# A change to a kernel

A Trainium2 kernel in raw Bass. Each change is traced through the code before it is run; then its result is given, and at the end why.

## The inputs

From the reference program:

~~~python
kernel_name = 'mk_flamingo_gated_d1_seqx_r4_1cbab5'
~~~

The reference program's inputs, by name, type and shape:

~~~text
x: float32 [2, 1024, 256]
ctx_1024: float32 [2, 64, 256]
g_xattn: float32 [1]
g_ffn: float32 [1]
L0_xattn_Wq: float32 [256, 1024]
L0_xattn_Wk: float32 [256, 1024]
L0_xattn_Wv: float32 [256, 1024]
L0_xattn_Wo: float32 [1024, 256]
L0_xattn_bo: float32 [256]
L0_ffn_gate_w: float32 [256, 8]
L0_ffn_w1: float32 [8, 256, 1024]
L0_ffn_b1: float32 [8, 1024]
L0_ffn_w2: float32 [8, 1024, 256]
L0_ffn_b2: float32 [8, 256]
~~~

## The kernel

This version passes the check below. Parts that the changes do not touch are left out, as marked.

~~~python
import concourse.bass as bass
from concourse import mybir
from contextlib import ExitStack
def gated_cross_attention_moe_kernel(nc, x, xT, ctx_tokens, g_xattn, g_ffn, Wq, Wk, Wv, Wo, bo,
                                     gate_w, w1, b1, w2, b2, out):
    f32 = mybir.dt.float32
    f32r = mybir.dt.float32r
    u32 = mybir.dt.uint32
    i32 = mybir.dt.int32
    ALU = mybir.AluOpType
    ACT = mybir.ActivationFunctionType
    AX = mybir.AxisListType.X
    ds = bass.ds
    P = 128
    B, M, D = ctx_tokens.shape
    S = out.shape[0] // B
    HD = 2 * Wv.shape[-1]
    DH = 64
    H = HD // DH
    E, _, F = w1.shape
    TOP = 2
    NT = B * S // P
    TB = S // P
    KD = D // P
# ... lines 25 to 30 stand in the diff
    NQ = B * TOP
    SCALE = DH ** -0.5
    EPS = 1e-5
    LEAD, LAG = 2, 3
    assert 2 * DH == P and 2 * M == P and B * M == P and TOP == 2 and NCH == 2 and KD == 2
    def x_block(b, t0, t1):
        first = next(n for n, (part, u0, u1) in enumerate(_X_BLOCKS) if part == b and u0 <= t0 and t1 <= u1)
        assert _X_BLOCKS[first] == (b, t0, t1)
        start = sum(P * (u1 - u0) * D for _, u0, u1 in _X_BLOCKS[:first])
        return x[start:start + P * (t1 - t0) * D].rearrange("(p t d) -> p t d", p=P, d=D)
    out_rows = out.rearrange("(b p t) d -> p b t d", b=B, t=TB)
    cursor = [(nc.sbuf_base + 63) // 64 * 64]
    def place(name, shape, dtype=f32, at=None):
        size = 4
        for n in shape[1:]:
            size *= n
        offset = cursor[0] if at is None else at[0]
        t = nc.alloc_sbuf_tensor_at(name, shape, dtype, offset=offset)
        (cursor if at is None else at)[0] = offset + (size + 31) // 32 * 32
        return t
    xt = place("xt", [P, NT, D])
    ident = place("ident", [P, P])
    gate_sb = place("gate_sb", [P, KD, E])
    stats1 = place("stats1", [P, NT, 6])
    stats2 = stats1
    mean1 = place("mean1", [P, NT])
    rstd1 = place("rstd1", [P, NT])
    mean2 = place("mean2", [P, NT])
    rstd2 = place("rstd2", [P, NT])
    ve_p = place("ve_p", [P, TB])
    nu_p = place("nu_p", [P, TB])
    ve_x = place("ve_x", [P, NT])
    ve_y = place("ve_y", [P, NT])
    dm = place("dm", [P, TB])
    nu = place("nu", [P, TB])
    gg = place("gg", [1, 2])
    tg_row = place("tg_row", [1, 2])
    tg = place("tg", [P, 2])
    mx = place("mx", [P, 2, H])
    sm = place("sm", [P, 2, H])
    rs = place("rs", [P, 2, H])
    ysum = place("ysum", [P, KD, NT])
    rep = place("rep", [P, KD])
    repb = place("repb", [P, KD, P])
    lg = place("lg", [P, E])
    top = place("top", [P, E])
    gap = place("gap", [P, 2])
    idx = place("idx", [P, B, E], u32)
    idxf = place("idxf", [P, TOP])
    hot = place("hot", [P, TOP, E])
    share = place("share", [P, TOP])
    mix = place("mix", [P, TOP + 1, E])
    b1T = place("b1T", [P, E, NF])
    b2T = place("b2T", [P, E, KD])
    b1m = place("b1m", [P, TOP, NF, E])
    b2m = place("b2m", [P, KD, E])
    ones_row = place("ones_row", [1, P])
    iota = place("iota", [P, E])
    b1sel = place("b1sel", [P, B, TOP, NF])
    b2sel = place("b2sel", [P, B, KD])
    swt = place("swt", [P, NQ])
    bo_rows = place("bo_rows", [M, D])
    warm_w = place("warm_w", [P, P])
    warm = place("warm", [1, 2])
    b2_rows = place("b2_rows", [E, D])
    mixT = place("mixT", [E, P])
    cursor[0] = (cursor[0] + 63) // 64 * 64
    first = [cursor[0]]
    wk_sb = place("wk_sb", [P, KD, HD], at=first)
    wv_sb = place("wv_sb", [P, KD, HD], at=first)
    wo_sb = place("wo_sb", [P, NP, D], at=first)
    wqT = place("wqT", [P, NP, D], at=first)
    kT_sb = place("kT_sb", [P, NP, B, M], at=first)
    vT_sb = place("vT_sb", [P, NP, B, M], at=first)
    ctx_sb = place("ctx_sb", [P, D], at=first)
    ctxT = place("ctxT", [P, KD, P], at=first)
    XT0, XT1 = 6, 14
    raw_home = [cursor[0]]
    xs = [place("xs0", [P, XT1 - XT0, KD, P], at=raw_home)]
    spread = [place("spread0", [P, 2, P, TB - XT0], at=raw_home)]
# ... lines 111 to 140 left out
    sx = place("sx", [P, 2, HM], at=second)
# ... lines 142 to 174 left out
    with stack:
        ps = stack.enter_context(nc.psum_tensor("ps", [P, 8, BANK], f32))
# ... lines 177 to 183 left out
        ld_g, ld_bo, ld_gate, ld_b12 = sem("ld_g"), sem("ld_bo"), sem("ld_gate"), sem("ld_b12")
# ... lines 185 to 197 left out
        scores_done, head_done, max_done, sub_done, exp_done, sum_done, recip_done, mul_done = (
            sem(n) for n in ("scores_done", "head_done", "max_done", "sub_done", "exp_done", "sum_done",
# ... lines 200 to 223 left out
        LOGITS = [2, 7]
# ... lines 225 to 230 left out
        LAST = (NQ - 1) * UNITS - 1
# ... lines 232 to 269 left out
        TILE_HOME = [(2, 0), (2, D), (3, 0), (SPARE, 0)]
        def tile_acc(j):
            bank, c0 = TILE_HOME[j]
            return ps[:, bank, c0:c0 + D]
# ... lines 274 to 301 left out
        def a_part(w, i):
            half, ct, odd = i // 4, i // 2 % 2, i % 2
            return w[:, ct, :].rearrange("p (b u m x) -> p u m b x", b=B, u=4, x=M)[:, 2 * half + odd, :, :, :]
# ... lines 305 to 329 left out
        def _(sp):
# ... lines 331 to 344 left out
            sp.dma_start(bo_rows[:, :], bo.rearrange("(o n) -> o n", o=1).broadcast_to([M, D])).then_inc(ld_bo, 16)
# ... lines 346 to 354 left out
            for i, (t0, t1) in enumerate(SPREAD_PARTS):
# ... lines 356 to 359 left out
                sp.dma_start(spread[i][:, :, :, :].rearrange("p r i t -> p (r i t)"),
                             x_stat[i].rearrange("(o r) i t -> o (r i t)", o=1).broadcast_to([P, 2 * P * (t1 - t0)])).then_inc(stat_in, 16)
# ... lines 362 to 396 left out
        def _(pool):
# ... lines 398 to 402 left out
            for e in range(E):
                last = nc.gpsimd.memset(iota[:, e:e + 1], float(e))
            last.then_inc(rows_ready, 1)
# ... lines 406 to 424 left out
            def step(s, par):
# ... lines 426 to 428 left out
                if active(t) and t < XT0 and t != X_BY_DVE:
                    wait_pos(pool, xT_done, t - 1)
                    tile = xt[:, ds(t, 1), :].rearrange("p o d -> p (o d)")
                    nc.gpsimd.tensor_tensor(xn[:, par, :], tile, mean1[:, ds(t, 1)].broadcast_to([P, D]),
                                            ALU.subtract).then_inc(xc_ready, 1)
                    pool.wait_ge(xc_ready, t + (t < X_BY_DVE))
                    nc.gpsimd.tensor_tensor(xn[:, par, :], xn[:, par, :], rstd1[:, ds(t, 1)].broadcast_to([P, D]),
                                            ALU.mult).then_inc(xn_ready, 1)
                t = s - 1
                if active(t):
                    q = (par - 1) % 2
                    pool.wait_ge(recip_done, t + 1)
                    for half in range(2):
                        hs = slice(half * H // 2, (half + 1) * H // 2)
                        pr = sx[:, q, half * BANK:(half + 1) * BANK].rearrange("p (h m) -> p h m", m=M)
                        nc.gpsimd.tensor_tensor(pr, pr, rs[:, q, hs].unsqueeze(2).broadcast_to([P, H // 2, M]),
# ... lines 445 to 448 left out
                    newton(*X_PARTS[1], rstd1, ve_x, 2)
                    pool.sem_inc(x_rstd, 1)
                if s == 4:
                    newton(*X_PARTS[2], rstd1, ve_x, 3)
                    pool.sem_inc(x_rstd, 1)
            def x_scaled(t):
                i = next(i for i, (t0, t1) in enumerate(SPREAD_PARTS) if t < t1)
                mean, rstd = (spread[i][:, row, :, t - SPREAD_PARTS[i][0]].unsqueeze(1).broadcast_to([P, KD, P])
                              for row in range(2))
                pool.wait_ge(xT_raw, 32)
                pool.wait_ge(stat_in, 16 * (i + 1))
                nc.gpsimd.tensor_tensor(x_raw(t), x_raw(t), mean, ALU.subtract).then_inc(xc_ready, 1)
                pool.wait_ge(xc_ready, t)
                nc.gpsimd.tensor_tensor(x_raw(t), x_raw(t), rstd, ALU.mult).then_inc(xT_ready, 1)
            pool.wait_ge(guess_ready, 1)
            run_steps(step)
        @block.scalar
        def _(act):
            act.dma_start(wk_sb[:, :, 0:HD // 2], Wk[0].rearrange("k p n -> p k n")).then_inc(ld_wk[0], 16)
            act.dma_start(gg[:, 0:1], g_xattn.rearrange("(o n) -> o n", o=1)).then_inc(ld_g, 16)
            act.dma_start(gg[:, 1:2], g_ffn.rearrange("(o n) -> o n", o=1)).then_inc(ld_g, 16)
            def y_high(t, bank, c0, until):
                act.wait_ge(yT_done, until)
                for k in range(KD):
                    last = nc.scalar.activation(yT_hi[:, k, t * P:(t + 1) * P],
                                                ps[:, bank, c0 + k * P:c0 + (k + 1) * P],
                                                ACT.Copy, accum_out=ysum[:, k, t:t + 1])
                last.then_inc(yhi_ready, 1)
            def route(b):
                act.wait_ge(gap_ready, b + 1)
                nc.scalar.activation(gap[:, 1:2], gap[:, 0:1], ACT.Tanh, scale=0.5 / S).then_inc(gap_done, 1)
            def w1_high(half):
                cols = slice(half * F // 2, (half + 1) * F // 2)
                act.wait_ge(staged_half[half], 16)
                nc.scalar.activation(w1_hi[:, :, cols], stage_w1[0][:, :, cols], ACT.Copy).then_inc(w_hi_done, 1)
            def w2_high(half):
                rows = slice(half * NF // 2, (half + 1) * NF // 2)
                act.wait_ge(staged_w2[0], 16)
                act.wait_ge(sel_ready, 1)
                nc.scalar.activation(w2_hi[0][:, rows, :], stage_w2[0][:, rows, :], ACT.Copy,
                                     scale=swt[:, 0:1]).then_inc(w_hi_done, 1)
            act.wait_ge(rows_ready, 1)
            nc.scalar.activation(warm[:, 0:1], ones_row[:, 0:1], ACT.Exp)
            act.wait_ge(ld_g, 32)
            nc.scalar.activation(tg_row[:, :], gg[:, :], ACT.Tanh).then_inc(tanh_done, 1)
            def group(kind, i):
                n = number[(kind, i)]
                bank = ps[:, GRP_BANK[(kind, i)], :]
                if kind in ("kT", "vT"):
                    act.wait_ge(grp_done, n + 1)
                    dst = kT_sb if kind == "kT" else vT_sb
                    nc.scalar.activation(dst[:, 4 * i:4 * i + 4, :, :].rearrange("p m b j -> p (m b j)"), bank, ACT.Copy,
                                         scale=SCALE if kind == "kT" else 1.0).then_inc(grp_act, 1)
                if kind == "A":
                    act.wait_ge(grp_done, n + 1)
                    nc.scalar.activation(a_part(a_hi, i), bank.rearrange("p (m b x) -> p m b x", m=4, b=B),
                                         ACT.Copy).then_inc(grp_hi, 1)
                if kind == "VW":
                    if i % 4 == 0:
                        act.wait_ge(bias_done, i // 4 + 1)
                    else:
                        act.wait_ge(grp_done, n + 1)
                    act.wait_ge(tg_ready, 1)
                    nc.scalar.activation(vw[:, 2 * i:2 * i + 2, 0:D], bank.rearrange("p (m n) -> p m n", m=2),
                                         ACT.Copy, scale=tg[:, 0:1]).then_inc(grp_hi, 1)
            def x_high(t):
                if t < XT0:
                    act.wait_ge(xT_done, t + 1)
                else:
                    act.wait_ge(xT_ready, t - XT0 + 1)
                wait_pos(act, scores_done, t - 1)
                src = ps[:, 7, 0:D].rearrange("p (k i) -> p k i", k=KD) if t < XT0 else x_raw(t)
                nc.scalar.activation(xT_hi[:, t % 2, :, :], src, ACT.Copy).then_inc(xhi_ready, 1)
            group("kT", 0)
            group("kT", 1)
            for g in A0[:7]:
                group(*g)
            x_high(0)
            group(*A0[7])
            group("vT", 0)
# ... lines 529 to 544 stand in the diff
            def step(s, par):
                t = s - 2
                if active(t):
                    for half in range(2):
                        act.wait_ge(pT_done, 2 * t + half + 1)
                        if half == 0:
                            wait_pos(act, out_done, t - 1)
                        nc.scalar.activation(pT_hi[:, par, 4 * half:4 * half + 4, :],
                                             ps[:, 4 + half, :].rearrange("p (m i) -> p m i", m=4),
                                             ACT.Copy).then_inc(phi_ready, 1)
                if s == 2:
                    heads(1)
                t = s - 1
                if active(t) and t >= 2:
                    exp_half(t)
                if s == 1:
                    for g in V0[2:5]:
                        group(*g)
                t = s + 1
                if active(t) and t >= 2:
                    x_high(t)
                if s == 1:
                    group(*V0[5])
                for y in (Y_WITH_X.get(s), Y_AFTER.get(s)):
                    if y is not None:
                        y_high(y, 7, D, y + 1)
                if s == NT - 1:
                    w1_high(0)
                if s == NT:
                    w1_high(1)
                    nc.scalar.activation(warm[:, 1:2], ones_row[:, 0:1], ACT.Gelu)
                if s == NT + 1:
                    w2_high(0)
                if s in LATE:
                    for odd in range(2):
                        group(LATE[s][0], LATE[s][1] + odd)
                if active(s) and s != 1:
                    heads(s)
                if s == ROUTE0:
                    route(0)
            run_steps(step)
            def finish(b, c):
                sum_is_through(act, b, c)
                if b == 0 and c == NCH - 1:
                    act.wait_ge(t_lo_done, 4 * B)
                nc.scalar.activation(oT[:, 0, c * CH:(c + 1) * CH], ps[:, 2 * c, :], ACT.Identity,
                                     bias=b2sel[:, b, 0:1]).then_inc(oT0_ready, 1)
            act.sem_inc(gelu_done, FREE_BANKS)
            def y_high_1(t):
                y_high(t, 6 + t % 2, 0, t + 1)
            def high(n):
                act.wait_ge(gelu_done, n + 1 + FREE_BANKS)
                act.wait_ge(w2_done, n + 1)
                nc.scalar.activation(h_hi[:, n % 4, :], gel[:, n % 4, :], ACT.Copy).then_inc(hhi_by_act, 1)
            def block_high(q, i):
                blk, slot, stage = WX_ORDER[i], q % TOP, stage_of(q)
                act.wait_ge(staged_w1[stage], 32 if q == NQ - 1 else 16)
                if i >= RAW:
                    act.wait_ge(sum_ready, counted(q, i - RAW + 1, SUMS))
                if q == NQ - 1:
                    act.wait_ge(prod_done, products(TURN, 0))
                nc.scalar.activation(wx_hi[slot][:, blk, :], raw_block(stage_w1[stage], blk),
                                     ACT.Copy).then_inc(wx_hi_done, 1)
            def rows_high(q, part):
                slot, stage, rows = q % TOP, stage_of(q), slice((1 - part) * UNITS, (2 - part) * UNITS)
                act.wait_ge(staged_w2[stage], 16 if q == 1 else 16 * q)
                act.wait_ge(w2_done, FREE_SPLITS + NCH * NF * (q - 1))
                nc.scalar.activation(w2_hi[slot][:, rows, :], stage_w2[stage][:, rows, :], ACT.Copy,
                                     scale=swt[:, q:q + 1]).then_inc(w2x_hi_done, 1)
            def differences_high(b, i):
                n = T_ORDER[i]
                act.wait_ge(t_raw, 8 * b + T_STEP[n])
                if b > 0:
                    act.wait_ge(prod_done, products(TURN - 1, {T2: 3, T1: 4, T3: 5, T4: 7}[n]))
                nc.scalar.activation(t_hi[:, n, :], traw[b][:, n, :], ACT.Copy).then_inc(t_hi_done, 1)
            def along_expert_0(n):
                if n in (3, 4):
                    rows_high(1, n - 3)
                if n in Y_AT:
                    y_high_1(Y_AT[n])
# ... lines 625 to 738 left out
        def _(dve):
# ... lines 740 to 765 left out
            stats_of = {}
            def x_stats(i, tiles):
                dve.wait_ge(ld_x[i], 16)
                for t in tiles:
                    nc.vector.bn_stats(stats1[:, t, :], xt[:, t, :]).then_inc(stats_done, 1)
                    stats_at[0] += 1
                    stats_of[t] = stats_at[0]
            def x_norm(i):
                t0, t1 = X_PARTS[i]
                dve.wait_ge(stats_done, stats_of[t1 - 1])
                norm(t0, t1, mean1, rstd1, ve_x, range(4) if i == 0 else (0,))
                dve.sem_inc(guess_ready, 1)
            def group(kind, i):
                n = number[(kind, i)]
                bank = ps[:, GRP_BANK[(kind, i)], :]
                if kind == "ctxT":
                    dve.wait_ge(grp_done, n + 1)
                    nc.vector.tensor_copy(ctxT[:, :, :], bank[:, 0:D].rearrange("p (k i) -> p k i", k=KD)).then_inc(grp_dve, 1)
                if kind == "vT":
                    dve.wait_ge(grp_done, n + 1)
                    nc.vector.tensor_copy(vT_sb[:, 4 * i:4 * i + 4, :, :].rearrange("p m b j -> p (m b j)"),
                                          bank).then_inc(grp_dve, 1)
                if kind == "A":
                    dve.wait_ge(grp_hi, HI_AT[(kind, i)])
                    nc.vector.tensor_tensor(a_part(a_lo, i), bank.rearrange("p (m b x) -> p m b x", m=4, b=B),
                                            as_f32(a_part(a_hi, i)), ALU.subtract).then_inc(grp_dve, 1)
                if kind == "VW":
                    dve.wait_ge(tg_ready, 1)
                    dve.wait_ge(grp_hi, HI_AT[(kind, i)])
                    nc.vector.scalar_tensor_tensor(vw[:, 2 * i:2 * i + 2, D:2 * D],
                                                   bank.rearrange("p (m n) -> p m n", m=2), tg[:, 0:1],
                                                   as_f32(vw[:, 2 * i:2 * i + 2, 0:D]), ALU.mult,
                                                   ALU.subtract).then_inc(grp_dve, 1)
            def out_bias(b):
                dve.wait_ge(ld_bo, 16)
                dve.wait_ge(grp_done, number[("VW", 4 * b)] + 1)
                head0 = ps[0:M, GRP_BANK[("VW", 4 * b)], 0:D]
                nc.vector.tensor_tensor(head0, head0, bo_rows[:, :], ALU.add).then_inc(bias_done, 1)
            def x_low(t):
                q = t % 2
                src = ps[:, 7, 0:D].rearrange("p (k i) -> p k i", k=KD)
                dve.wait_ge(xhi_ready, t + 1)
                nc.vector.tensor_tensor(xT_lo[:, q, :, :], src, as_f32(xT_hi[:, q, :, :]),
                                        ALU.subtract).then_inc(xlo_ready, 1)
            nc.vector.memset(warm_w[:, :], 0.0).then_inc(warm_ready, 1)
            dve.sem_inc(hlo_ready, FREE_GELS)
            group("ctxT", 0)
            x_stats(0, range(0, 2))
            x_stats(1, range(2, TB // 2))
            x_norm(0)
            group(*A0[0])
            dve.wait_ge(tg_spread, 1)
            nc.vector.tensor_copy(tg[:, :], ps[:, 7, 0:2]).then_inc(tg_ready, 1)
            for g in A0[1:6]:
                group(*g)
            x_low(0)
            for g in A0[6:]:
                group(*g)
            x_low(1)
            x_stats(2, range(TB // 2, TB))
            def step(s, par):
                if active(s - LAG):
                    residual(s - LAG)
                    if s != NT + 1:
                        residual_stats(s - LAG)
                if s in (6, 10):
                    y_guess((s - 6) // 4)
                if s == ROUTE0:
                    route_pick(0)
                t = s - 2
                if active(t):
                    for half in range(2):
                        dve.wait_ge(phi_ready, 2 * t + half + 1)
                        nc.vector.tensor_tensor(pT_lo[:, par, 4 * half:4 * half + 4, :],
                                                ps[:, 4 + half, :].rearrange("p (m i) -> p m i", m=4),
                                                as_f32(pT_hi[:, par, 4 * half:4 * half + 4, :]),
                                                ALU.subtract).then_inc(plo_ready, 1)
                if s == NT + 1:
                    residual_stats(s - LAG)
                t = s - 1
# ... lines 846 to 852 stand in the diff
                    wait_pos(dve, mul_done, 2 * (t - 1))
                    nc.vector.reciprocal(rs[:, q, :], sm[:, q, :]).then_inc(recip_done, 1)
                if s + LEAD == X_BY_DVE:
                    x = s + LEAD
                    dve.wait_ge(x_rstd, 1)
                    dve.wait_ge(xT_done, x - 1)
                    nc.vector.tensor_scalar(xn[:, par, :], xt[:, x, :], mean1[:, x:x + 1], rstd1[:, x:x + 1],
                                            ALU.subtract, ALU.mult).then_inc(xn_by_dve, 1)
                if s == 1:
                    for g in V0[2:5]:
                        group(*g)
                t = s + 1
                if active(t) and t >= 2:
                    q = (par + 1) % 2
                    dve.wait_ge(xhi_ready, t + 1)
                    src = ps[:, 7, 0:D].rearrange("p (k i) -> p k i", k=KD) if t < XT0 else x_raw(t)
                    nc.vector.tensor_tensor(xT_lo[:, q, :, :], src, as_f32(xT_hi[:, q, :, :]),
                                            ALU.subtract).then_inc(xlo_ready, 1)
                if s in Y_WITH_X:
                    y_low(Y_WITH_X[s], 7, D, Y_WITH_X[s] + 1)
                t = s
                if active(t):
                    dve.wait_ge(scores_done, t + 1)
                    sc = ps[:, 2 * par:2 * par + 2, :].rearrange("p a (h m) -> p (a h) m", m=M)
                    nc.vector.tensor_reduce(mx[:, par, :], sc, AX, ALU.max, negate=True).then_inc(max_done, 1)
                    if LATE.get(s) == ("VW", 4):
                        out_bias(1)
                t = s
# ... lines 881 to 889 stand in the diff
                if s == 0:
                    group("vT", 1)
                    out_bias(0)
                    x_norm(1)
                if s == 1:
                    group(*V0[5])
                if s in LATE:
                    for odd in range(2):
                        group(LATE[s][0], LATE[s][1] + odd)
                if s in (2, 3):
                    x_stats(3, range(TB + 4 * (s - 2), TB + 4 * (s - 2) + 4))
                if s == 4:
                    x_norm(2)
                if s == 14:
                    y_guess((s - 6) // 4)
                for y in (Y_WITH_X.get(s + 1), Y_AFTER.get(s + 1)):
                    if y is not None:
                        y_tile(y)
                if s == ROUTE0 - 1:
                    route_means(0)
                if s == NT - 1:
                    w1_low_first()
                if s == NT:
                    w1_low(0)
                    route_shares(0)
                if s == NT + 1:
                    w1_low(1)
                    route_mix(0)
                    w2_low(0)
            def residual(t):
                tile = xt[:, ds(t, 1), :].rearrange("p o d -> p (o d)")
                q = t % 2
                dve.wait_ge(out_done, t + 1)
                nc.vector.tensor_tensor(tile, ps[:, 6, q * D:(q + 1) * D], tile, ALU.add).then_inc(x1_done, 1)
            def residual_stats(t):
                dve.wait_ge(x1_done, t + 1)
                nc.vector.bn_stats(stats2[:, t, :], xt[:, t, :]).then_inc(stats_done, 1)
                stats_at[0] += 1
                stats_of[("x1", t)] = stats_at[0]
            def y_guess(i):
                t0, t1 = Y_PARTS[i]
                dve.wait_ge(stats_done, stats_of[("x1", t1 - 1)])
                norm(t0, t1, mean2, rstd2, ve_y, range(4) if i == 3 else (0,))
                dve.sem_inc(guess_ready, 1)
            def y_tile(t):
                dve.wait_ge(y_rstd, t // 4 + 1)
                wait_pos(dve, yT_done, t - 1)
                nc.vector.tensor_scalar(yb[:, t % 2, :], xt[:, t, :], mean2[:, t:t + 1], rstd2[:, t:t + 1],
                                        ALU.subtract, ALU.mult).then_inc(y_ready, 1)
            def y_low(t, bank, c0, until):
                dve.wait_ge(yhi_ready, until)
                nc.vector.tensor_tensor(yT_lo[:, :, t * P:(t + 1) * P],
                                        ps[:, bank, c0:c0 + D].rearrange("p (k i) -> p k i", k=KD),
                                        as_f32(yT_hi[:, :, t * P:(t + 1) * P]), ALU.subtract).then_inc(ylo_ready, 1)
            def route_means(b):
                link(nc.vector.tensor_reduce(rep[:, :], ysum[:, :, b * TB:(b + 1) * TB], AX, ALU.add))
                nc.vector.tensor_copy(repb[:, :, :], rep[:, :].unsqueeze(2).broadcast_to([P, KD, P])).then_inc(rep_ready, 1)
            def route_pick(b):
                dve.wait_ge(logits_done, b + 1)
                link(nc.vector.tensor_copy(lg[:, :], ps[:, LOGITS[b], D:D + E]))
                link(nc.vector.max(top[:, :], lg[:, :]))
                nc.vector.max_index(idx[:, b, :], top[:, :], lg[:, :]).then_inc(idx_ready, 1)
                nc.vector.tensor_tensor(gap[:, 0:1], top[:, 0:1], top[:, 1:2], ALU.subtract).then_inc(gap_ready, 1)
                dve.wait_ge(idx_ready, b + 1)
                link(nc.vector.tensor_copy(idxf[:, :], idx[:, b, 0:TOP]))
                nc.vector.tensor_tensor(hot[:, :, :], iota[:, :].unsqueeze(1).broadcast_to([P, TOP, E]),
                                        idxf[:, :].unsqueeze(2).broadcast_to([P, TOP, E]), ALU.is_equal)
            def route_shares(b):
                sw = swt[:, b * TOP:(b + 1) * TOP]
                dve.wait_ge(gap_done, b + 1)
                if b == 0:
                    dve.wait_ge(ld_b12, 32)
                nc.vector.tensor_scalar(share[:, 0:1], gap[:, 1:2], 0.5, 0.5, ALU.mult, ALU.add)
                link(nc.vector.tensor_scalar(share[:, 1:2], gap[:, 1:2], -0.5, 0.5, ALU.mult, ALU.add))
                nc.vector.tensor_tensor(b1m[:, :, :, :], b1T[:, :, :].rearrange("p e f -> p f e").unsqueeze(1).broadcast_to([P, TOP, NF, E]),
                                        hot[:, :, :].unsqueeze(2).broadcast_to([P, TOP, NF, E]), ALU.mult)
                link(nc.vector.tensor_scalar(sw, share[:, :], tg[:, 1:2], None, ALU.mult))
                link(nc.vector.tensor_reduce(b1sel[:, b, :, :], b1m[:, :, :, :], AX, ALU.add))
                dve.sem_inc(sel_ready, 1)
            def route_mix(b):
# ... lines 970 to 973 left out
                link(nc.vector.tensor_tensor(b2m[:, :, :], b2T[:, :, :].rearrange("p e k -> p k e"),
                                             mix[:, 2, :].unsqueeze(1).broadcast_to([P, KD, E]), ALU.mult))
# ... lines 976 to 1129 left out
            def b2_row():
                dve.wait_ge(b2_done, 1)
                tiles = xt[:, T_END:NT, :]
                row = ps[:, BETA, 0:D].unsqueeze(1).broadcast_to([P, NT - T_END, D])
# ... lines 1134 to 1256 left out
        def _(pe):
# ... lines 1258 to 1260 left out
                for _ in range(n):
                    mm(ps[:, 7, 0:P], warm_w[:, :], warm_w[:, :], start=True, stop=True)
            def three(acc, hi_w, lo_w, hi_x, lo_x, start, stop):
                mm(acc, hi_w, hi_x, start=start, stop=False)
                mm(acc, hi_w, lo_x, start=False, stop=False)
                return mm(acc, lo_w, hi_x, start=False, stop=stop)
            def group(kind, i):
                bank = ps[:, GRP_BANK[(kind, i)], :]
                if GRP_BEFORE[(kind, i)]:
                    wait_group_read(pe, *GRP_BEFORE[(kind, i)])
                if kind == "ctxT":
                    pe.wait_ge(ident_ready, 1)
                    pe.wait_ge(ld_ctx, 16)
                    for k in range(KD):
                        last = nc.tensor.transpose(bank[:, k * P:(k + 1) * P], ctx_sb[:, k * P:(k + 1) * P], ident[:, :])
                if kind in ("kT", "vT"):
                    w_sb = wk_sb if kind == "kT" else wv_sb
                    pe.wait_ge(ld_wk[i] if kind == "kT" else ld_wv[i], 16)
                    wait_group_read(pe, "ctxT", 0)
                    for m in range(4):
                        for k in range(KD):
                            c0 = (4 * i + m) * P
                            last = mm(bank[:, m * P:(m + 1) * P], w_sb[:, k, c0:c0 + P], ctxT[:, k, :],
                                      start=(k == 0), stop=(k == KD - 1))
                last.then_inc(grp_done, 1)
            def two_banks(kind, i):
                banks = []
                for odd in range(2):
                    banks.append(ps[:, GRP_BANK[(kind, i + odd)], :])
                    if GRP_BEFORE[(kind, i + odd)]:
                        wait_group_read(pe, *GRP_BEFORE[(kind, i + odd)])
                return banks
            def score_pair(i):
                half, ct = i // 4, i // 2 % 2
                banks = two_banks("A", i)
                wait_group_read(pe, "kT", half)
                pe.wait_ge(ld_wq[half], 16)
                for m in range(4):
                    for odd in range(2):
                        r = slice(odd * DH, (odd + 1) * DH)
                        last = mm(banks[odd][:, m * P:(m + 1) * P], wqT[r, 4 * half + m, ct * P:(ct + 1) * P],
                                  kT_sb[r, 4 * half + m, :, :].rearrange("p b j -> p (b j)"), start=True, stop=True)
                        if m == 3:
                            last.then_inc(grp_done, 1)
            def value_pair(i):
                b, half = i // 4, i // 2 % 2
                banks = two_banks("VW", i)
                pe.wait_ge(ld_wo, 16)
                wait_group_read(pe, "vT", half)
                for c in range(2):
                    for pos in range(2):
                        m = 4 * half + 2 * c + pos
                        for odd in range(2):
                            r = slice(odd * DH, (odd + 1) * DH)
                            last = mm(banks[odd][pos * M:(pos + 1) * M, c * D:(c + 1) * D], vT_sb[r, m, b, :],
                                      wo_sb[r, m, :], start=True, stop=True)
                            if c == 1 and pos == 1:
                                last.then_inc(grp_done, 1)
            warm_up(6)
            group("ctxT", 0)
            warm_up(3)
            group("kT", 0)
            group("kT", 1)
            pe.wait_ge(rows_ready, 1)
            pe.wait_ge(tanh_done, 1)
            mm(ps[:, 7, 0:2], ones_row[:, :], tg_row[:, :], start=True, stop=True).then_inc(tg_spread, 1)
            for i in range(0, 8, 2):
                score_pair(i)
            def step(s, par):
                t = s - 2
                if active(t):
                    if t == 0:
                        wait_group_read(pe, "VW", 1)
                    for half in range(2):
                        pe.wait_ge(mul_done, 2 * t + half + 1)
                        wait_pos(pe, plo_ready, 2 * t + half - 1)
                        for m in range(4):
                            c0 = (4 * half + m) * P
                            last = nc.tensor.transpose(ps[:, 4 + half, m * P:(m + 1) * P],
                                                       sx[:, par, c0:c0 + P], ident[:, :])
# ... lines 1341 to 1346 stand in the diff
                        pe.wait_ge(w_lo_done, 1)
                    for f in EARLY[s]:
                        if EARLY_BANK[f] == 3:
                            pe.wait_ge(head_done, NT)
                        first_layer(0, f)
                if s == ROUTE0:
                    pe.wait_ge(sub_done, s)
                    route(0)
                t = s + 1
                if s in Y_WITH_X:
                    wait_pos(pe, ylo_ready, len([1 for at in (Y_WITH_X, Y_AFTER) for n in at if n < s]))
                    y_transpose(Y_WITH_X[s], 7, D)
                if active(t) and t < XT0:
                    q = (par + 1) % 2
                    if t == X_BY_DVE:
                        pe.wait_ge(xn_by_dve, 1)
                    else:
                        pe.wait_ge(xn_ready, t + (t < X_BY_DVE))
                    wait_pos(pe, xlo_ready, t)
                    if t == 0:
                        pe.wait_ge(tg_ready, 1)
                    for k in range(KD):
                        last = nc.tensor.transpose(ps[:, 7, k * P:(k + 1) * P], xn[:, q, k * P:(k + 1) * P], ident[:, :])
                    last.then_inc(xT_done, 1)
                if s == -1:
                    group("vT", 0)
                t = s
                if active(t):
                    if t == 1:
                        wait_group_read(pe, "vT", 0)
                        wait_group_read(pe, "vT", 1)
                    if t == 2:
                        wait_group_read(pe, "VW", 2)
                    if s - 1 in LATE:
                        wait_group_read(pe, LATE[s - 1][0], LATE[s - 1][1] + 1)
                    pe.wait_ge(xlo_ready, t + 1)
                    wait_pos(pe, sub_done, t - 1)
                    wait_pos(pe, head_done, t - 1)
                    if t == ROUTE0 + 1:
                        pe.wait_ge(idx_ready, 1)
                    boff = (t // TB) * HM
                    for c in range(2):
                        if t < 2:
                            wait_group_read(pe, "A", 4 * c + 3)
                        for k in range(KD):
                            lo, hi = xT_lo[:, par, k, :], xT_hi[:, par, k, :]
                            wh, wl = (w[:, k, ds(boff + c * BANK, BANK)] for w in (a_hi, a_lo))
                            last = three(ps[:, 2 * par + c, :], hi, lo, wh, wl, k == 0, k == KD - 1)
                    last.then_inc(scores_done, 1)
                if s == 0:
                    group("vT", 1)
                    value_pair(0)
                    pe.wait_ge(sub_done, 1)
                    value_pair(2)
                if s in LATE:
                    pe.wait_ge(sub_done, s)
                    pe.wait_ge(head_done, s)
                    value_pair(LATE[s][1])
                t = s - 2
                if active(t):
                    if t % TB == 0:
                        wait_group_read(pe, "VW", 4 * (t // TB) + 3)
                    wait_pos(pe, x1_done, t - 1)
                    bm = (t // TB) * NP
                    acc = ps[:, 6, par * D:(par + 1) * D]
                    for m in range(NP):
                        if m % 4 == 0:
                            pe.wait_ge(plo_ready, 2 * t + m // 4 + 1)
                        if m == 3 and s in Y_AFTER:
                            pe.wait_ge(ylo_ready, Y_AFTER[s])
                            y_transpose(Y_AFTER[s], 7, D)
                        vh, vl = (vw[:, ds(bm + m, 1), c * D:(c + 1) * D].rearrange("p o n -> p (o n)") for c in range(2))
                        last = three(acc, pT_hi[:, par, m, :], pT_lo[:, par, m, :], vh, vl, m == 0, m == NP - 1)
                    last.then_inc(out_done, 1)
            def y_transpose(t, bank, c0):
                pe.wait_ge(y_ready, t + 1)
                for k in range(KD):
                    last = nc.tensor.transpose(ps[:, bank, c0 + k * P:c0 + (k + 1) * P],
                                               yb[:, t % 2, k * P:(k + 1) * P], ident[:, :])
                last.then_inc(yT_done, 1)
            def route(b):
                pe.wait_ge(rep_ready, b + 1)
                pe.wait_ge(ylo_ready, (b + 1) * TB)
                pe.wait_ge(ld_gate, 16)
                for k in range(KD):
                    last = mm(ps[:, LOGITS[b], D:D + E], repb[:, k, :], gate_sb[:, k, :], start=(k == 0), stop=(k == KD - 1))
                last.then_inc(logits_done, 1)
            def first_layer(c, f):
                n, tok = c * NF + f, c * CH
                h_bank = EARLY_BANK[f] if n < 3 else 4 + f % 2
                if n >= OWN_BANK:
                    pe.wait_ge(gelu_done, n + 1)
                for k in range(KD):
                    hi, lo = (w[:, k, f * P:(f + 1) * P] for w in (w1_hi, w1_lo))
                    last = three(ps[:, h_bank, :], hi, lo, yT_hi[:, k, ds(tok, CH)], yT_lo[:, k, ds(tok, CH)],
                                 k == 0, k == KD - 1)
                last.then_inc(h_done, 1)
# ... lines 1444 to 1446 left out
            def token_tile(g, i, j):
                q, f, n = expert_of(g), piece_of(g, i)[0], h_of(g, i)
                first, last = q == TOP and f == 0, (g, i) == (LAST, C21)
# ... lines 1450 to 1453 left out
                return mm(acc, lo, w2_hi[slot][:, f, :], start=False, stop=last, skip_group_check=True)
# ... lines 1455 to 1462 left out
            def second_layer_half(c, f, n, d, w_hi, w_lo, start, stop):
# ... lines 1464 to 1466 left out
                last = three(ps[:, c * KD + d, :], hi, lo, h_hi[:, n % 4, :], h_lo[:, n % 4, :], start, stop)
                if d == KD - 1:
                    last.then_inc(w2_done, 1)
# ... lines 1470 to 1478 left out
            def half_of(g, i, d):
# ... lines 1480 to 1494 left out
                for j in (2 * d, 2 * d + 1):
                    last = token_tile(g, i, j)
                if d == KD - 1:
                    last.then_inc(w2_done, 1)
            def back(pair):
# ... lines 1500 to 1504 left out
                for j in range(2 * KD):
                    t0 = (2 * pair + j // KD) * P % S
                    last = nc.tensor.transpose(ps[:, back_bank(pair), j * P:(j + 1) * P],
                                               oT[:, j % KD, t0:t0 + P], ident[:, :])
                last.then_inc(oTT_done, 1)
# ... lines 1510 to 1636 left out
            def last_tiles(g):
# ... lines 1638 to 1645 left out
                for j in range(CH // P):
                    last = token_tile(g, C21, j)
                    if j > 0:
                        last.then_inc(tile_done, 1)
# ... lines 1650 to 1694 left out
~~~

## The check

Each version is built for the chip and then run in the instruction-level simulator with its race detector on. The run must end, and the outputs must be finite and agree with the reference within bounds. A version can fail by a data race, a semaphore race, a deadlock, NaN or inf, wrong values, a read of memory that it has not written, or a refusal by the build. The simulator fills memory that was never written with NaN and refuses most reads of bytes that still belong to an earlier tile. The race detector takes semaphore waits and drains, with what follows from them, as order. Queue order serves between TensorE's matmuls and transposes, except in the row-tile case below; on another engine it does not order a compute instruction's write after an earlier compute instruction's read, whatever the distance. It also counts as data races, when nothing orders them, two engines on one PSUM bank and 32-partition quadrant, reads included; two matmuls from different row tiles of one tiling mode into one bank and quadrant; and two Pool instructions in which different Q7 cores both read or both write the same 16 partitions, the cores being counted from each operand's start partition. A wait on an engine's compute instruction covers its earlier compute instructions. Most reads of SBUF or PSUM bytes last written under another tensor's name are refused, padding included.

## Change 1, to the kernel above

~~~diff
--- before.py
+++ after.py
@@ -25,6 +25,8 @@
     NP = HD // P
     NF = F // P
     HM = H * M
+    def by_dve(t):
+        return H // 2 - (2 if t >= 2 else 0)
     CH = 512
     NCH = S // CH
     BANK = 512
@@ -529,16 +531,19 @@
             x_high(1)
             def exp_half(t):
                 act.wait_ge(sub_done, t + 1)
-                nc.scalar.activation(sx[:, t % 2, 0:BANK], sx[:, t % 2, 0:BANK], ACT.Exp).then_inc(exp_done, 1)
+                own = sx[:, t % 2, 0:by_dve(t) * M]
+                nc.scalar.activation(own, own, ACT.Exp).then_inc(exp_done, 1)
             def heads(t):
                 par = t % 2
                 act.wait_ge(max_done, t + 1)
                 wait_pos(act, pT_done, 2 * (t - 1))
-                for h in range(H // 2, H):
+                for h in [*range(H // 2, H), *range(by_dve(t), H // 2)]:
                     if t < 2 and h == H // 2 + 3:
                         exp_half(t)
+                    if h == by_dve(t) and h < H // 2:
+                        act.wait_ge(sub_done, t + 1)
                     c0 = h * M
-                    last = nc.scalar.activation(sx[:, par, c0:c0 + M], ps[:, 2 * par + 1, c0 - BANK:c0 - BANK + M],
+                    last = nc.scalar.activation(sx[:, par, c0:c0 + M], ps[:, 2 * par + c0 // BANK, c0 % BANK:c0 % BANK + M],
                                                 ACT.Exp, bias=mx[:, par, h:h + 1],
                                                 accum_out=sm[:, par, h:h + 1])
                 last.then_inc(head_done, 1)
@@ -846,7 +851,7 @@
                 if active(t):
                     q = (par - 1) % 2
                     dve.wait_ge(exp_done, t + 1)
-                    nc.vector.tensor_reduce(sm[:, q, 0:H // 2], sx[:, q, 0:BANK].rearrange("p (h m) -> p h m", m=M),
+                    nc.vector.tensor_reduce(sm[:, q, 0:by_dve(t)], sx[:, q, 0:by_dve(t) * M].rearrange("p (h m) -> p h m", m=M),
                                             AX, ALU.add).then_inc(sum_done, 1)
                     dve.wait_ge(sum_done, t + 1)
                     dve.wait_ge(head_done, t + 1)
@@ -881,9 +886,10 @@
                 if active(t):
                     dve.wait_ge(max_done, t + 1)
                     wait_pos(dve, pT_done, 2 * (t - 1))
-                    nc.vector.tensor_tensor(sx[:, par, 0:BANK].rearrange("p (h m) -> p h m", m=M),
-                                            sc[:, 0:H // 2, :],
-                                            mx[:, par, 0:H // 2].unsqueeze(2).broadcast_to([P, H // 2, M]),
+                    own = by_dve(t)
+                    nc.vector.tensor_tensor(sx[:, par, 0:own * M].rearrange("p (h m) -> p h m", m=M),
+                                            sc[:, 0:own, :],
+                                            mx[:, par, 0:own].unsqueeze(2).broadcast_to([P, own, M]),
                                             ALU.add).then_inc(sub_done, 1)
                 if s in Y_AFTER:
                     y_low(Y_AFTER[s], 7, D, Y_AFTER[s] + 1)
@@ -1341,6 +1347,7 @@
                         last.then_inc(pT_done, 1)
                 if s in EARLY:
                     pe.wait_ge(sub_done, NT)
+                    pe.wait_ge(head_done, NT)
                     if s == NT:
                         pe.wait_ge(w1_first, 1)
                     else:
~~~

### Trace

1. Hunks in order.
 - `by_dve(t)`: new helper, `H // 2` for t < 2 and `H // 2 - 2` after that.
 - `exp_half`: the in-place Exp covers `sx[:, t % 2, 0:by_dve(t) * M]`.
 - `heads`: heads `by_dve(t)` to H//2 are appended, with a `sub_done` wait before the first; the PSUM index becomes `2 * par + c0 // BANK`, `c0 % BANK`. Touches sx, sm, mx, both score banks and `head_done`.
 - DVE `tensor_reduce`: sums only the first `by_dve(t)` heads into sm.
 - DVE subtraction: only `own` heads.
 - PE `if s in EARLY`: adds `pe.wait_ge(head_done, NT)`.

2. Sizes. The asserts give M = 64, D = 256 and B = 2. The scores fill two banks of 512 columns, `(h m)` with m = 64, so H = 16 and HM = 1024. S = NCH·512 = 1024, so TB = 8 and NT = 16. Thus `by_dve` is 8 for t = 0 and 1, and 6 from t = 2 on.

3. Indices in `heads`. For t = 0 the list is 8..15 and the second range is empty; `exp_half` still fires at h = 11. For h = 8, c0 = 512, giving bank 2·par+1, column 0, as before. For t = 2 the list is 8..15, 6, 7. For h = 6, c0 = 384, giving bank 2·par, columns 384:448; h = 7 gives 448:512. All in bounds. The operands are a PSUM read, an SBUF write, a [P,1] bias and an accumulator, the same kind as the other heads, legal for ScalarE.

4. Does every byte of sx and sm still get written before it is read? For t ≥ 2, DVE and the half Exp cover sx 0:384, and ACT covers 384:512 and 512:1024. sm 0:6 comes from the reduction and 6:16 from `accum_out`. The reciprocal stands behind `dve.wait_ge(head_done, t + 1)`, and Pool multiplies after `recip_done`. Complete, and ordered through those waits.

5. Reuse of sx, sm and mx. `wait_pos(act, pT_done, 2 * (t - 1))` covers the transposes of tile t-2, hence its multiplication and, through `recip_done`, the read of sm. At t = 2 this covers the full-width DVE writes of tile 0 too. mx of tile t is overwritten by the maximum of tile t+2, which follows `scores_done`; those scores wait on `head_done` t+1. Closed.

6. Could the new `sub_done` wait hang? DVE's sub(t) needs `max_done` and `pT_done` of tile t-2, and not heads(t). The DVE reciprocal of tile t, which needs `head_done`, comes a step later. No cycle appears here.

7. The new PSUM read: ACT reads bank 2·par after `sub_done` t+1. That keeps it apart from DVE's own reading of the bank, and `max_done` keeps it apart from the maximum. Every later PE writer of bank 2·par must now wait on `head_done` as well. The printed writers in PE's `step`, in turn:
 - scores(t+2): `wait_pos(pe, sub_done, t - 1)` and `wait_pos(pe, head_done, t - 1)`. Both stand, so covered.
 - `value_pair(2)` at s == 0 behind `sub_done` 1: tile 0 has by_dve = 8, so ACT reads nothing of bank 0. Covered.
 - `LATE`: `sub_done` s and `head_done` s. Covered.
 - `EARLY`: now also `head_done` NT. Covered.
 - `route(0)` at `s == ROUTE0`: only `pe.wait_ge(sub_done, s)`.

8. `route(0)` closely. It writes `ps[:, LOGITS[b], D:D + E]` with `LOGITS = [2, 7]`, so bank 2, columns from 256. The value of ROUTE0 is not printed. The scores take `if t == ROUTE0 + 1: pe.wait_ge(idx_ready, 1)`, which protects the logits from the next scores in bank 2. Bank 2 is the first bank of odd tiles, so ROUTE0 + 1 is odd and ROUTE0 is even. Then tile ROUTE0 - 1 is odd and has banks 2 and 3, and `sub_done` ROUTE0 is precisely the DVE release of its bank 2. The two y parts needed for batch 0 are guessed at s = 6 and s = 10, so ROUTE0 is well above 2. An example is ROUTE0 = 14 with tile 13.

9. In that example, heads(13) on ACT goes through heads 8..15, waits `sub_done` ≥ 14, then reads bank 2, columns 384:512. PE waits `sub_done` ≥ 14 and writes bank 2, columns 256:264. The same increment releases both. The columns differ, but the bank and all four quadrants are shared; the Trainium skill's PSUM page says that a collision goes by bank and quadrant, disjoint columns included.

10. Does another PE wait imply `head_done` 14? The candidates:
 - `mul_done` 26 at tile 12: behind the reciprocal of tile 12, thus `head_done` 13. Too early.
 - `plo_ready` 24 at tile 12, half 1: tile 11, whose pT_hi copies stand in ACT step 13, ahead of heads(13).
 - `rep_ready` 1: DVE `route_means(0)` at the end of step 13. Its ysum comes from `y_high`, which ACT issues before `heads(s)` in its step.
 - `ylo_ready` TB: in PE's step, `route(0)` stands before `y_transpose`, so the last transpose for batch 0 was at step 13 or earlier, and its `y_high` precedes heads(13).
 - `ld_gate`: a DMA.
 - The scores of tile 14, with their `head_done` 14, come after `route(0)` in PE's step.
 - The `EARLY` wait applies only from the end: it needs `sub_done` NT, while ROUTE0 + 1 is still a tile.
None closes it.

11. A second pair: DVE `route_pick(0)` at step ROUTE0 copies from bank 2 after `logits_done`, and stands before the `head_done` wait of the reciprocal in that step. It too can meet ACT's reads of heads 6 and 7.

12. Forecast: values and progress hold up, and no build rule is broken. The fault is the unordered PE write of the logits against ACT's new reads of bank 2 in tile ROUTE0 - 1. The race detector needs only the missing order, so it should report a PSUM bank race. What is not printed is ROUTE0 itself; its parity follows from the `idx_ready` guard.

Verdict before the run: it fails with a data race (chance of passing: 6 in 100).

### Result

The version failed with a data race.

~~~text
PsumBankConflict: PSUM bank conflict (core 0): PE WRITE(ps) and the earlier Activation READ(ps) both use PSUM bank 2, partitions 0-31, and nothing orders them: the earlier instruction is Activation instruction #228 and engine PE is only synchronized with Activation instructions through #218.
Prior Instruction I-923 : ACT Activation out=[dt.float32@sx_119_set+1472:[[2048, 128], [1, 64]], dt.float32@sm_67_set+23:[[32, 128], [1, 1]]] in=[dt.float32@ps_set+1472:[[4096, 128], [1, 64]], dt.float32@mx_66_set+23:[[32, 128], [1, 1]], 1, 0] func=ActivationFunctionType.Exp  update:S[head_done]++1
Current Instruction I-3567 :  PE Matmult wait:S[ld_gate]>=16 out=[dt.float32@ps_set+1280:[[4096, 128], [1, 8]]] in=[dt.float32@gate_sb_51_set:[[16, 128], [1, 8]], dt.float32@repb_71_set:[[256, 128], [1, 128]]] start_tensor_calc=True stop_tensor_calc=False tile_size=(128, 128) tile_position=(0, 0) 
~~~

## Trying a fix

Step 9 found it: PE's Matmult at ps+1280 is bank 2, column 256, the logits; ACT's read at ps+1472 is bank 2, column 448, head 7 (mx+23), ending in `head_done`. That is Activation #228; PE knows Activation only through #218. `route(0)` needs `head_done` ROUTE0, which closes step 11's pair through `logits_done`.

~~~diff
--- before.py
+++ after.py
@@ -1359,4 +1359,5 @@
                 if s == ROUTE0:
                     pe.wait_ge(sub_done, s)
+                    pe.wait_ge(head_done, s)
                     route(0)
                 t = s + 1
~~~

`heads` increments `head_done` once per tile, so count s at `s == ROUTE0` covers tile ROUTE0 - 1. That increment needs `sub_done` from the preceding DVE step and transposes from the preceding PE step, so no cycle appears. `route_pick(0)` follows `logits_done`, hence the same ACT reads. Values do not change. The remaining risk is a left-out user of a score bank or an unprinted ordering that the first race hid; the printed writers look covered. Chance of passing: 90 in 100.

The patched version passed the check.

The run confirms that the logits write is ordered behind ScalarE's reads; the patched version was not run on a chip. The patch cures the fault. It keeps the change whole and gives up the overlap of `route(0)`, and of PE work queued behind it, with the `heads` activations of tile ROUTE0 - 1 that are still to finish after `sub_done` ROUTE0. No run tested the added `head_done` wait at `EARLY` alone.

## Why change 1 failed

The rule that decides is the one in step 9: two engines on one PSUM bank and quadrant need an order between them, whatever the columns, by the check and by the Trainium skill's PSUM page.

In the earlier passing kernel `heads` read only bank `2 * par + 1`, so `sub_done` released all of bank 2. By that page a chip would be harmed when the two overlap: a `PSUM_COLLISION` error and mostly wrong data for the reader (not run).

The trace in hindsight. Steps 9 and 10 decided it, and the reported pair is the one that they foresaw. One clause of step 10 is false: the scores of tile 14 wait on `head_done` 13, by `wait_pos(pe, head_done, t - 1)`, and not on 14. They come after `route(0)` in any case, so the step's conclusion holds. `ROUTE0` is not printed: step 8 derives its parity from the `idx_ready` guard and uses 14 as an example, and the message bears out the odd tile. The remark on the y parts rests on `Y_PARTS`, left out.

Step 11's second pair, `route_pick` on DVE against the same reads, was not reported. The patched version orders it too, since `logits_done` now follows `head_done` s.

To carry over. When a change lets another engine read a PSUM bank, go through every access to that bank and the same quadrants by the other engines, reads and small side outputs in other columns included. Check that waits, direct or through other engines, order each one before or after the new read; an order with the old reader alone is not enough.
